# A change to a kernel

A Trainium2 kernel in Tile. Each change is traced through the code before it is run; then its result is given, and at the end why.

## The inputs

From the reference program:

~~~python
kernel_name = 'mk_xattn_ffn_d1_seqx_r4_fa3e8d'
~~~

The reference program's inputs, by name, type and shape:

~~~text
x: float32 [8, 256, 512]
fside_S2_0: float32 [256]
ctx_2048: float32 [8, 256, 512]
L0_xattn_k: float32 [32, 512]
L0_ffn_gate_w: float32 [8, 512]
L0_ffn_shared_wg: float32 [704, 512]
L0_ffn_shared_wu: float32 [704, 512]
L0_ffn_shared_wd: float32 [512, 704]
L0_ffn_exp_wg: float32 [8, 352, 512]
L0_ffn_exp_wu: float32 [8, 352, 512]
L0_ffn_exp_wd: float32 [8, 512, 352]
~~~

## The kernel

This version passes the check below. Parts that the changes do not touch are left out, as marked.

~~~python
from contextlib import ExitStack
import concourse.bass as bass
import concourse.tile as tile
from concourse import mybir
from concourse.masks import make_identity
from concourse._compat import with_exitstack
F32 = mybir.dt.float32
I32 = mybir.dt.int32
AF = mybir.ActivationFunctionType
ALU = mybir.AluOpType
AX = mybir.AxisListType
PE = mybir.EngineType.PE
P = 128
B, D, L = 8, 256, 512
NH = 8
H = D // NH
NT = 16
R = D // NT
NTOK = NT * P
NLB = L // P
NCHUNK = 4
TPC = NT // NCHUNK
TC = TPC * P
NEXP = 8
# ... lines 25 to 27 left out
NSF = 6
LAST = SFF % P
SEVEN = 3
HT = TC // 2
NGU = 2 * NLB * FF
NWD = len(F_TILES) * L
Q = 32
NQ = P // Q
# ... lines 36 to 38 left out
NPURE, NMIX, NCOND = 26, NEXP, 16
NSURE, NHALF = NPURE + NMIX, NMIX + NCOND
NBLK = NPURE + NHALF
HP = P // 2
SIN, SOUT = (0, 0, 1, 1), (0, 1, 1, 0)
BIN, BOUT = (1, 3, 0, 2), (0, 2, 1, 3)
# ... lines 45 to 49 left out
H9 = 10
# ... lines 51 to 55 left out
def tile_xattn_moe(
# ... lines 57 to 64 left out
    sgu: bass.AP,
# ... lines 66 to 69 left out
):
    nc = tc.nc
    V, G, A, T, S = nc.vector, nc.gpsimd, nc.scalar, nc.tensor, nc.sync
    ctx.enter_context(tc.manual_schedule())
    PS = bass.MemoryType.PSUM
    def pool(name, bufs=1, stack=ctx, **kw):
        return stack.enter_context(tc.tile_pool(name=name, bufs=bufs, **kw))
    shared_scope, conv_scope, ps_scope = ExitStack(), ExitStack(), ExitStack()
    const = pool("const")
    small = pool("small", 2)
# ... lines 80 to 86 left out
    def load_tile(t):
        if t < NT:
            x1[t] = cvp.tile([P, L], F32, tag="x1", name=f"x1_{t}")
            S.dma_start(out=x1[t], in_=xv[t])
            ctxT[t] = cvp.tile([P, NLB + 2, B, R], F32, tag="ctx", name=f"ctxT_{t}", bufs=CTXBUFS)
            S.dma_start(out=ctxT[t], in_=cT[t])
    def load_residual(t):
        if 0 <= t < NT:
            x2[t] = shp.tile([P, L], F32, tag="x2", name=f"x2_{t}", bufs=9)
            S.dma_start(out=x2[t], in_=x[t])
    def load_toeplitz(h):
        if h < H:
            tzs[h] = cvp.tile([P, NTZ], F32, tag="tz", name=f"tz_{h}", bufs=TZBUFS)
            S.dma_start(out=tzs[h], in_=toep[h])
# ... lines 101 to 106 left out
    A.activation(const.tile([P, 1], F32, name="table_first"), ones[:, :1], AF.Sqrt)
# ... lines 108 to 112 left out
    S.dma_start(out=skip_sb, in_=skip.partition_broadcast(P))
    gw_sb = const.tile([P, NLB, 32], F32, name="gw_sb")
    G.memset(gw_sb, 0.0)
    S.dma_start(out=gw_sb[:, :, :NEXP], in_=gwT.rearrange("(k p) e -> p k e", p=P))
# ... lines 117 to 133 left out
    def iota(name, n, step, mult, base=0, dtype=F32):
        t = const.tile([P, n], dtype, name=name)
        G.iota(
# ... lines 137 to 139 left out
            channel_multiplier=mult,
# ... lines 141 to 143 left out
    tokoff = iota("tokoff", NT, P, 1, base=-NTOK)
# ... lines 145 to 148 left out
    xv_d = [dram.tile([P, L], F32, name=f"xv_d{t}") for t in range(NT)]
# ... lines 150 to 154 left out
    S.dma_start(out=table.rearrange("(p c) f -> p (c f)", p=P), in_=zero[:, : 2 * NCOL])
    S.dma_start(out=xn_d[NTOK:, :], in_=zero)
    S.dma_start(out=out[NTOK:, :], in_=zero)
    entries = const.tile([P, NCHUNK, TPC, 2, 2], F32, name="entries")
    masks = []
    for n in range(2):
# ... lines 161 to 163 left out
        masks.append(const.tile([P, 2 * TPC + 1, NEXP], F32, name=f"mask{n}"))
        G.memset(masks[n], 0.0)
    wshd = shp.tile([P, NSF, L], F32, name="wshd")
    wst_d = [dram.tile([P, 14 * P], F32, name=f"wst_d{ft}") for ft in range(NSF - 1)]
    raw, ups = {}, {}
    def raw_load(ft):
        tag, n = ("hT", NSF * TC) if ft % 2 == 0 else ("tb", 4 * TC)
        whole = shp.tile([P, n], F32, tag=tag, name=f"raw_{ft}")
        raw[ft] = whole[:, : 14 * P]
        S.dma_start(out=raw[ft][:, : 8 * P], in_=sgu[:, ft * 8 * P : (ft + 1) * 8 * P])
    def raw_sums(ft):
        def q(n):
            return raw[ft][:, n * 2 * P : (n + 1) * 2 * P]
        G.tensor_tensor(q(4), q(2), q(3), ALU.add)
# ... lines 178 to 180 left out
    def raw_store(ft):
        S.dma_start(out=wst_d[ft], in_=raw.pop(ft))
    def load_up(n):
        if n >= NCHUNK * NSF:
            return
        c, ft = divmod(n, NSF)
        if c >= SEVEN and ft in (2, 3):
            if ft == 2:
                both = shp.tile([P, 2, 8, P], F32, tag="tb", name=f"wst_{c}")
                ups[n], ups[n + 1] = both[:, 0], both[:, 1]
            w = ups[n]
        else:
            w = ups[n] = shp.tile([P, 14, P], F32, tag="wst", name=f"wst_{c}_{ft}", bufs=2)
# ... lines 194 to 202 stand in the diff
        )
        for half in range(2):
            S.dma_start(
                out=wshd[half * LAST : (half + 1) * LAST, NSF - 1], in_=sd[(NSF - 1) * P :]
            )
    def stats(mv, n, src):
        st = small.tile([P, V.BN_STATS_DIM], F32, tag="st", name=f"st{n}")
        V.bn_stats(st, src)
        V.bn_aggr(mv, st)
    eps = const.tile([P, 1], F32, name="eps")
    G.memset(eps, EPS)
    def root(n, var, scale):
        r = small.tile([P, 1], F32, tag="rstd", name=f"rstd{n}", bufs=3)
        A.activation(r, var, AF.Sqrt, scale=scale, bias=eps)
        return r
    def sums_of(src, scratch, n):
        mean = small.tile([P, 1], F32, tag="mean", name=f"mean{n}")
        var = small.tile([P, 1], F32, tag="var", name=f"var{n}")
        A.activation(scratch, src, AF.Identity, accum_out=mean)
# ... lines 222 to 231 stand in the diff
        nb = small.tile([P, 1], F32, tag="nb", name=f"nb{n}", bufs=3)
        V.scalar_tensor_tensor(nb, mv[:, 0:1], -1.0, r, ALU.mult, ALU.mult)
        return r, nb
    def normed(xn, src, rb):
        A.activation(xn, src, AF.Identity, scale=rb[0], bias=rb[1])
    def transposed(dst, src, n):
        pt = ps_tp.tile([P, NLB, P], F32, tag="tp", name=f"pt{n}")
        for k in range(NLB):
            T.transpose(pt[:, k, :], src[:, k * P : (k + 1) * P], ident)
        A.copy(dst, pt)
    vT, convT, xfT, xn1, xn2 = {}, {}, {}, {}, {}
    def make_first_vT():
        vT[0] = cvp.tile([P, NLB, B, R], F32, tag="vT", name="vT_0")
        xn = xn1.pop(0)
# ... lines 246 to 249 left out
        first = BIN.index(0)
        for at in slice(first, first + 1), slice(0, first), slice(first + 1, NLB):
            A.copy(vT[0][:, at].rearrange("p k b r -> p k (b r)"), pt[:, at])
    def make_vT(t):
        vT[t] = cvp.tile([P, NLB, B, R], F32, tag="vT", name=f"vT_{t}")
        transposed(vT[t].rearrange("p k b r -> p k (b r)"), xn1.pop(t), f"v_{t}")
    xq = {}
    def quarters(key, rows_d):
        xq[key] = cvp.tile([P, NQ, P], F32, tag="xq", name=f"xq_{key[0]}{key[1]}", bufs=3)
        for q in range(NQ):
            S.dma_start(
                out=xq[key][q * Q : (q + 1) * Q],
                in_=rows_d[:, q * P : (q + 1) * P].rearrange("(c b) m -> b c m", b=Q),
            )
    def squares_T(dst, key):
        V.transpose(
            dst.rearrange("p k (c b) -> p c k b", b=Q),
            xq.pop(key).rearrange("p c (k a) -> p c k a", a=Q),
        )
    ahead = {}
    def first_sums(t):
        if t >= NT:
            return
        xn1[t] = cvp.tile([P, NQ, NLB, Q], F32, tag="xn1", name=f"xn1_{t}", bufs=2)
        ahead[t] = sums_of(x1[t], xn1[t].rearrange("p s k a -> p (s k a)"), f"1_{t}")
# ... lines 275 to 284 stand in the diff
    def square_vT(t):
        vT[t] = cvp.tile([P, NLB, B, R], F32, tag="vT", name=f"vT_{t}")
        squares_T(vT[t].rearrange("p k b r -> p k (b r)"), ("v", t))
    def second_norm(t, rb):
        xn = cvp.tile([P, L], F32, tag="xn2", name=f"xn2_{t}", bufs=2)
        normed(xn, x2[t], rb)
        A.dma_start(out=xn_d[t * P : (t + 1) * P, :], in_=xn)
        if t < NT - 1:
            return
        xn2[t] = cvp.tile([P, NLB, NQ, Q], F32, tag="xn1", name="xn2_kqa", bufs=2)
        A.copy(xn2[t], xn.rearrange("p (q k a) -> p k q a", q=NQ, a=Q))
    def xfT_of(t):
        c, i = divmod(t, TPC)
        if i == 0:
            xfT[c] = shp.tile([P, NLB, TPC, P], F32, tag="xfT", name=f"xfT_{c}", bufs=2)
        return xfT[c][:, :, i, :]
    def square_xfT(t):
        squares_T(xfT_of(t), ("f", t))
    def make_xfT(t):
        transposed(xfT_of(t), xn2.pop(t).rearrange("p k q a -> p (k q a)"), f"f_{t}")
# ... lines 305 to 308 left out
    def make_kv(h):
        if h >= H:
# ... lines 311 to 313 left out
        for mb in range(NLB):
            at = BIN.index(mb)
            G.tensor_tensor(
                kv[:, at],
                vT[t][:, at, :, cols].unsqueeze(2).to_broadcast([P, B, NH, NH]),
                ctxT[t][:, at, :, cols].unsqueeze(3).to_broadcast([P, B, NH, NH]),
                ALU.mult,
            )
        kvs[h] = kv
        if h >= H9:
            ks = rows.tile([P, L], F32, tag="xg", name=f"ks_{h}")
            flat = kv.rearrange("p k b j i -> p k (b j i)")
            G.tensor_tensor(ks, flat[:, BIN.index(0)], flat[:, BIN.index(1)], ALU.add)
            td = cvp.tile([P, 2, P], F32, tag="td", name=f"td_{h}", bufs=2)
# ... lines 328 to 334 stand in the diff
            ks, td = kss.pop(h)
            same = ps_tp.tile([P, L], F32, tag="tp", name=f"same_{h}")
        pss = {
            n: ps_acc.tile([P, 2, B, NH, NH], F32, tag="acc", name=f"cv_{h}_{n}")
            for n in ((1, 0) if nine else (0, 1))
        }
        places = [BOUT.index(lb) for lb in range(NLB)]
        banks = [pss[n // 2][:, n % 2].rearrange("p b j i -> p (b j i)") for n in places]
        half = slice(0, HP), slice(HP, P)
        whole = slice(0, P)
        others = [0, 1, 1, 2] if nine else [0, 1, 2, 3]
        total = [[n + 1 + (half_of != SOUT[lb]) for half_of in range(2)] for lb, n in enumerate(others)]
        left = [list(n) for n in total]
        def product(lb, w, x, cols=whole):
            here = [n for n in range(2) if cols.start <= n * HP < cols.stop]
            first = left[lb][here[0]] == total[lb][here[0]]
            for n in here:
                left[lb][n] -= 1
            return T.matmul(
                banks[lb][cols],
                lhsT=w,
                rhs=x,
                start=first,
                stop=all(left[lb][n] == 0 for n in here),
            )
        def of(at, n=2, rows=whole):
            return tz[rows, at * HP : (at + n) * HP]
        def diagonal():
            def corner(lb, same_in, same_out):
# ... lines 364 to 366 left out
                return product(lb, of(at, 1, half[n]), kv[half[n], BIN.index(lb)], cols)
            for lb in range(NLB):
                ins = corner(lb, False, False)
            for lb in range(NLB):
                corner(lb, True, True)
            tc.add_manual_dep(
                T.nop().ins,
                ins.ins.name,
                mybir.DependencyInfo(mybir.DependencyClass.Sync, mybir.DependencyReason.DATA),
                reason="two halves of the array add to one place of a bank",
# ... lines 377 to 381 left out
        elif not nine:
            order = [None, (0, 2), (1, 2), (0, 1), (0, 3), (1, 3), (2, 3)]
        else:
            order = [(0, 1), (2, 3)]
            T.matmul(same, lhsT=of(TZ_AT[0, 2]), rhs=ks, start=True, stop=True)
            again, turned = [
                rows.tile([P, L], F32, tag="xg", name=f"{name}_{h}") for name in ("same", "turned")
            ]
            for n in range(2):
                A.copy(turned[half[n]], same[half[1 - n]])
            A.copy(again, same)
            boths[h] = {2: again, 3: turned}
        for pair in order:
            if pair is None:
                diagonal()
            else:
                mb, lb = pair
                product(lb, of(TZ_AT[pair]), kv[:, BIN.index(mb)])
# ... lines 400 to 405 stand in the diff
        t, cols = head_cols(h)
        if t not in convT:
            convT[t] = cvp.tile([P, NLB, B, R], F32, tag="conv", name=f"convT_{t}", bufs=2)
        for i, lb in enumerate(BOUT[2 * n : 2 * n + 2]):
            if lb in boths.get(h, ()):
                bank = ps[:, i].rearrange("p b j i -> p (b j i)")
                V.tensor_tensor(bank, bank, boths[h].pop(lb), ALU.add)
        prod = cvp.tile([P, 2 * B, NH, NH], F32, tag="prod", name=f"prod_{h}_{n}", bufs=1)
        two = slice(2 * n, 2 * n + 2)
        V.tensor_tensor(
            prod,
            ps.rearrange("p k b j i -> p (k b) j i"),
            ctxT[t][:, 2 + 2 * n : 4 + 2 * n, :, cols]
            .rearrange("p k b i -> p (k b) i")
            .unsqueeze(2)
            .to_broadcast([P, 2 * B, NH, NH]),
            ALU.mult,
        )
        V.tensor_reduce(
            convT[t][:, two, :, cols].rearrange("p k b j -> p (k b) j"), prod, AX.X, ALU.add
        )
    skips, sums = {}, {}
    BY_HEAD = "p k b (h i) -> p (k b h) i"
    def skip_products(h):
        if h >= H:
# ... lines 431 to 434 left out
        G.tensor_tensor(
# ... lines 436 to 438 left out
            ALU.mult,
        )
    def skip_sum(t):
        if t >= NT:
            return
        n = 2 * B * 2
        sums[t] = small.tile([P, 3 * n], F32, tag="w", name=f"w_{t}")
        V.tensor_reduce(
            sums[t][:, : 2 * n], skips[t].rearrange(BY_HEAD, i=NH), AX.X, ALU.add
        )
    def skip_turn(t):
        if t >= NT:
            return
        n = 2 * B * 2
        for half in range(2):
            A.copy(
                sums[t][half * HP : (half + 1) * HP, 2 * n :],
                sums[t][(1 - half) * HP : (2 - half) * HP, :n],
            )
    def skip_spread(t):
        if t >= NT:
            return
        G.tensor_tensor(
            skips[t].rearrange(BY_HEAD, i=NH),
            ctxT[t][:, 2:].rearrange(BY_HEAD, i=NH),
            sums.pop(t)[:, 2 * B * 2 :].unsqueeze(2).to_broadcast([P, NLB * B * 2, NH]),
            ALU.mult,
        )
    def add_skip(t):
        V.tensor_tensor(convT[t], convT[t], skips.pop(t), ALU.add)
# ... lines 469 to 474 left out
    def residual_squares(t):
        rt = rows.tile([P, NQ, NLB, Q], F32, tag="xT", name=f"rt_{t}", bufs=3)
        V.transpose(
            rt,
            convT[t].rearrange("p k b r -> p k (b r)").rearrange("p k (j b) -> p j k b", b=Q),
        )
        S.dma_start(out=cv_d[t], in_=rt.rearrange("p j k a -> p (j k a)"))
        rd = rows.tile([P, NQ, NLB, Q], F32, tag="xT", name=f"rd_{t}", bufs=3)
        for j in range(NQ):
            S.dma_start(
# ... lines 485 to 488 left out
    def add_residual(t):
# ... lines 490 to 492 left out
        V.tensor_tensor(x2[t], x2[t], res.pop(t), ALU.add)
    def add_residual_T(t):
        ps = res.pop(t).rearrange("p k (i a) -> p k i a", a=Q)
        v = x2[t].rearrange("p (i k a) -> p k i a", i=NQ, a=Q)
        V.tensor_tensor(v, v, ps, ALU.add)
    lg, plT, picks = {}, {}, {}
    scatters = []
    def route_logits(c):
# ... lines 501 to 509 left out
        lg[c] = small.tile([P, TC], F32, tag="lg", name=f"lg_{c}")
        A.copy(lg[c], pl)
# ... lines 512 to 518 left out
    def route_scores(c):
        logit = small.tile(shape, F32, tag="logit", name=f"logit_{c}")
        V.tensor_reduce(
# ... lines 522 to 524 left out
            ALU.add,
        )
        A.activation(plT[c][:, :, :NEXP], logit, AF.Sigmoid)
    def route_pick(c):
        def rt(name, s=shape, dtype=F32):
            return small.tile(s, dtype, tag=name, name=f"{name}_{c}")
        ps = plT.pop(c)
# ... lines 532 to 534 left out
        best = rt("best", [P, TPC])
        top, sel = [], []
        for n in range(2):
            src = left if n else score
            top.append(rt(f"top{n}", [P, TPC]))
            sel.append(rt(f"sel{n}"))
            V.tensor_reduce(top[n], src, AX.X, ALU.max)
            V.tensor_tensor(key, src, along(top[n]), ALU.is_equal)
            V.tensor_tensor(key, key, rank.unsqueeze(1).to_broadcast(shape), ALU.mult)
            V.tensor_reduce(best, key, AX.X, ALU.max)
            V.tensor_tensor(sel[n], key, along(best), ALU.is_equal)
            if n == 0:
                V.scalar_tensor_tensor(left, sel[0], -2.0, score, ALU.mult, ALU.add)
        second, den = pt(3, 1)[:, :, 0], ps[:, :, 3 * 32 + 1]
        V.tensor_reduce(second, left, AX.X, ALU.max)
        V.tensor_tensor(den, top[0], second, ALU.add)
        V.tensor_scalar(den, den, 1e-20, 1.0 / SCALE, ALU.add, ALU.mult)
        V.reciprocal(den, den)
        entry = entries[:, c]
        for n in range(2):
            V.tensor_tensor(entry[:, :, n, 1], top[n], den, ALU.mult)
        mask = masks[c % 2]
        V.tensor_tensor(key, key, along(best), ALU.is_equal)
        V.tensor_tensor(mask[:, TPC : 2 * TPC], sel[0], key, ALU.add)
        picks[c] = (sel, entry, mask)
    ranks = {}
    def route_ranks(c):
        _, _, mask = picks[c]
        ps = ps_tp.tile([P, TPC + 1, NEXP], F32, tag="tp", name=f"rk_{c}")
# ... lines 564 to 572 left out
    def route_places(c):
        def rt(name, s=shape, dtype=F32):
            return small.tile(s, dtype, tag=name, name=f"{name}_{c}")
        sel, entry, _ = picks.pop(c)
        ps = ranks.pop(c)
        pos = ps[:, :TPC]
        V.tensor_tensor(pos, pos, place.unsqueeze(1).to_broadcast(shape), ALU.add)
        V.tensor_tensor(place, place, ps[:, TPC], ALU.add)
        for n in range(2):
            at, to = rt("at"), rt(f"to{n}", [P, TPC], I32)
            V.tensor_tensor(at, pos, sel[n], ALU.mult)
            with nc.allow_low_precision(reason="whole numbers below 2**14"):
                V.tensor_reduce(to, at, AX.X, ALU.add)
            for i in range(TPC):
                ins = G.indirect_dma_start(
                    out=table,
                    out_offset=bass.IndirectOffsetOnAxis(ap=to[:, i : i + 1], axis=0),
# ... lines 590 to 594 left out
                tc.declare_no_dep(ins.ins, group="table", reason="no two rows have one place")
                tc.add_to_no_dep_group("table", ins.ins)
                scatters.append(ins)
    hTs, tbs = {}, {}
    owed = []
    def token_sums(c, engine):
        tb = tbs[c] = shp.tile([P, 4, 2, HT], F32, tag="tb", name=f"tb_{c}")
        b11, b12, b21, b22 = [
            xfT[c][:, k : k + 2].rearrange("p k i t -> p k (i t)")[:, :, n : n + HT]
            for k in (0, 2)
            for n in (0, HT)
        ]
        t1, t2, t3, t4 = [tb[:, n] for n in range(4)]
        engine.tensor_tensor(t1, b12, b11, ALU.subtract)
# ... lines 609 to 615 stand in the diff
            hTs[c] = shp.tile([P, NSF, TC], F32, tag="hT", name=f"hT_{c}")
        pair = ps_acc.tile([P, 2, TC], F32, tag="acc", name=f"gu_{c}_{ft}")
        first, second = slice(0, HT), slice(HT, TC)
# ... lines 619 to 682 stand in the diff
        rhs = [xfT[c][:, k].rearrange("p i t -> p (i t)") for k in range(NLB)]
        pair = ps_acc.tile([P, 2, TC], F32, tag="acc", name=f"gu_{c}_{ft}")
        def product(n):
            ps = pair[:, n]
            for k in range(NLB):
                T.matmul(
                    ps, lhsT=w7[:, n * NLB + k], rhs=rhs[k], start=(k == 0), stop=(k == NLB - 1)
                )
            return ps
        if ft < NSF - 1:
            w = P
            g, u = product(0), product(1)
        else:
            w = LAST
            g = product(0)
            u = g[w:]
# ... lines 699 to 704 stand in the diff
                V.tensor_tensor(hTs[c][:, ft, :], sg, u, ALU.mult)
                return
            for half in range(2):
                V.tensor_tensor(
                    by_half(hTs[c][half * w : (half + 1) * w, ft], half),
                    by_half(sg[:w], half),
                    by_half(u, half),
                    ALU.mult,
                )
        owed.append(rest)
    def by_half(a, half):
        return a.rearrange("p (i h t) -> p i h t", h=2, t=P)[:, :, half]
# ... lines 717 to 724 stand in the diff
        ps = both[-1][:, i % 2]
        for ft in range(NSF - 1):
            T.matmul(
                ps,
                lhsT=hTs[c][:, ft, i * P : (i + 1) * P],
                rhs=wshd[:, ft, :],
                start=(ft == 0),
                stop=False,
            )
        pair.append((t, ps))
        if i % 2 == 0:
            return
        for half, (tt, pp) in enumerate(pair):
            at = slice(half * LAST, (half + 1) * LAST)
            j = tt - c * TPC
            T.matmul(
                pp,
                lhsT=hTs[c][at, NSF - 1, j * P : (j + 1) * P],
                rhs=wshd[at, NSF - 1, :],
# ... lines 744 to 746 left out
        ready = pair[:]
        pair.clear()
        def rest():
            for tt, pp in ready:
                V.tensor_tensor(x2[tt], pp, x2[tt], ALU.add)
                S.dma_start(out=out[tt * P : (tt + 1) * P, :], in_=x2[tt])
        owed.append(rest)
    def down_steps(c, i, n):
        for j in range(i, i + n):
            down_step(c, j)
    steps = []
    for c in range(NCHUNK):
# ... lines 759 to 767 stand in the diff
        V.tensor_tensor(place, place, base, ALU.subtract)
        counts = small.tile([P, TC], F32, tag="lg", name="counts")
        full = counts[:, : NEXP * CPE].rearrange("p (e i) -> p e i", i=CPE)
        V.tensor_tensor(
            full,
            place.unsqueeze(2).to_broadcast([P, NEXP, CPE]),
            thresh.unsqueeze(1).to_broadcast([P, NEXP, CPE]),
            ALU.is_gt,
        )
        nblk = g("nblk", [P, NEXP])
        V.tensor_reduce(nblk, full, AX.X, ALU.add)
        V.tensor_scalar_max(nblk, nblk, 1.0)
        ends = g("ends", [P, 2 * NEXP])
        V.tensor_copy(ends[:, 0:1], nblk[:, 0:1])
        for e in range(1, NEXP):
            V.tensor_tensor(ends[:, e : e + 1], ends[:, e - 1 : e], nblk[:, e : e + 1], ALU.add)
        gap = g("gap", [P, NEXP])
        V.tensor_scalar(gap, nblk, -1.0, float(CPE), ALU.mult, ALU.add)
# ... lines 786 to 795 left out
        with nc.allow_low_precision(reason="whole numbers below 8"):
            V.tensor_reduce(ek, past[:, :, : NEXP - 1], AX.X, ALU.add)
        V.tensor_tensor(past, past, gap.unsqueeze(1).to_broadcast(full_k), ALU.mult)
        col = g("col", [P, NPURE])
        V.tensor_reduce(col, past, AX.X, ALU.add)
        V.tensor_tensor(col, col, blockno, ALU.add)
# ... lines 802 to 804 left out
    def half_experts(nblk, ends):
        odd = g("odd", [P, NEXP])
        V.scalar_tensor_tensor(odd, nblk, -float(P), place, ALU.mult, ALU.add)
        V.tensor_scalar(odd, odd, float(HP), None, ALU.is_gt)
        V.tensor_scalar(ends[:, :NEXP], ends[:, :NEXP], 2.0, None, ALU.mult)
        V.tensor_scalar(nblk, nblk, 2.0, None, ALU.mult)
        begin = g("begin", [P, 1])
        V.tensor_scalar_max(begin, ends[:, NEXP - 1 : NEXP], 2.0 * NPURE)
        for e in range(NEXP):
            at = NEXP + e
            V.tensor_tensor(
                ends[:, at : at + 1],
                ends[:, at - 1 : at] if e else begin,
                odd[:, e : e + 1],
                ALU.add,
            )
        skip_by = g("skip_by", [P, 2 * NEXP])
        most = NEXP - 1
        V.tensor_scalar(skip_by[:, :NEXP], nblk, -1.0, float(HALVES), ALU.mult, ALU.add)
        V.tensor_tensor(skip_by[:, NEXP:-1], skip_by[:, :most], nblk[:, 1:], ALU.add)
        V.tensor_tensor(skip_by[:, NEXP:-1], skip_by[:, NEXP:-1], odd[:, :most], ALU.subtract)
        turn = skip_by[:, most:NEXP]
        V.tensor_scalar(turn, turn, nblk[:, 0:1], ends[:, most:NEXP], ALU.add, ALU.add)
        V.tensor_scalar(turn, turn, begin, -float(HALVES * NEXP), ALU.subtract, ALU.add)
        V.memset(skip_by[:, -1:], 4096.0)
        segs = [P, NHALF, 2 * NEXP]
        past = small.tile([P, TC], F32, tag="lg", name="past_half")[:, : NHALF * 2 * NEXP]
# ... lines 832 to 838 left out
        V.tensor_tensor(past, past, skip_by.unsqueeze(1).to_broadcast(segs), ALU.mult)
        half = g("half", [P, NHALF])
        V.tensor_reduce(half, past, AX.X, ALU.add)
        V.tensor_tensor(half, half, halfno, ALU.add)
# ... lines 843 to 850 left out
        with nc.allow_low_precision(reason="whole numbers below 8"):
            V.tensor_reduce(eh, past[:, :, : NEXP - 1], AX.X, ALU.add)
        any_half = g("any_half", [P, 2, NHALF])
        for n in range(2):
            V.tensor_scalar(any_half[:, n], half, float(-n), lane2, ALU.add, ALU.is_equal)
# ... lines 856 to 860 left out
    def load_table():
        tab = const.tile([P, P, 2], F32, name="tab")
        second, first = slice(HP, P), slice(0, HP)
        by_block = table.rearrange("(k b) f -> k b f", b=P)
        most = P - 16
        for p0, p1, to, k0, half in (
            (0, P, first, 0, second),
            (0, most, second, 1, first),
            (most, P - 1, second, most + 1, first),
            (P - 1, P, second, 0, first),
        ):
            ins = S.dma_start(out=tab[p0:p1, to], in_=by_block[k0 : k0 + p1 - p0, half])
            for s in scatters:
                tc.add_manual_dep(
                    ins.ins,
                    s.ins.name,
# ... lines 877 to 879 left out
                    reason="the table's rows come from all of them",
# ... lines 881 to 884 left out
    gate = g("gate", [P, NBLK])
    def lay_rows(to, ps, name, at=slice(0, P)):
        spare = g(name, [P, to.shape[1]])
        V.tensor_scalar(spare[at], ps, 0.0, lane[at], ALU.is_equal, ALU.mult)
        V.scalar_tensor_tensor(to, ps, float(NTOK), spare[at], ALU.add, ALU.add)
    def slots(tab, pick):
        ps = ps_tp.tile([P, 2, NPURE], F32, tag="tp", name="slots_ps")
# ... lines 892 to 894 left out
        V.tensor_copy(gate[:, :NPURE], ps[:, 1, :])
    def half_slots(any_half, first_half):
        ps = ps_tp.tile([P, 3, NHALF], F32, tag="tp", name="halves_ps")
# ... lines 898 to 907 left out
        for at, f, to in ((1, 0, 0), (1, 1, 1), (0, 0, 2)):
            T.matmul(
                ps[halves[at], to, :NMIX],
# ... lines 911 to 915 left out
        for n, m in enumerate((NHALF, NMIX)):
            at, cols = halves[n], slice(NPURE, NPURE + m)
            lay_rows(row[at, cols], ps[at, 0, :m], f"spare_{n}", at)
            V.tensor_copy(gate[at, cols], ps[at, 1, :m])
        lay_rows(second_row, ps[halves[0], 2, :NMIX], "spare_2", halves[0])
    def first_of_all(t):
        mv = small.tile([P, V.BN_AGGR_DIM], F32, tag="mv", name=f"mvp_{t}")
        stats(mv, f"p_{t}", x1[t])
        xn1[t] = cvp.tile([P, L], F32, tag="xn1", name=f"xn1_{t}", bufs=2)
        r = root(f"p_{t}", mv[:, 1:2], 1.0)
        V.reciprocal(r, r)
        V.tensor_scalar(xn1[t], x1.pop(t), mv[:, 0:1], r, ALU.subtract, ALU.mult)
    first_of_all(0)
    warm = ps_acc.tile([P, 2, L], F32, tag="acc", name="warm")[:, 0, : 2 * P]
    def fill(n):
        for _ in range(n):
# ... lines 932 to 934 left out
    fill(FILL)
    make_kv(0)
    first_of_all(1)
    make_kv(1)
    skip_products(0)
    skip_products(1)
    lane2 = iota("lane2", 1, 0, 2)
    blockno = iota("blockno", NPURE, 1, 0)
    halfno = iota("halfno", NHALF, 1, 0, base=2 * NPURE)
    thresh = iota("thresh", CPE, P, 0, base=P)
    expert_thresh = iota("expert_thresh", NEXP - 1, HALVES, 0, base=HALVES)
# ... lines 946 to 960 stand in the diff
    def step():
        nonlocal done
        _, f, *a = next(todo)
        f(*a)
        done += 1
    for h in range(H):
        t, odd = divmod(h, 2)
        load_toeplitz(h + 2)
        if not odd:
            load_tile(t + 3)
# ... lines 971 to 1008 stand in the diff
                residual_squares(t - 1)
            if t + 1 < NT:
                square_vT(t + 1)
            if t > 1 and not picks_here:
                square_xfT(t - 2)
        if picks_here:
            route_pick(c)
        if c >= 0 and r == 4:
            route_places(c)
# ... lines 1018 to 1028 stand in the diff
        if odd:
            skip_spread(t)
        make_kv(h + 2)
        skip_products(h + 2)
        for f, ft in raw_plan.get(h, ()):
            if f is not raw_load:
                f(ft)
        if r == 0 and 0 <= c < SEVEN:
# ... lines 1037 to 1047 stand in the diff
            if r == 1:
                route_T(c)
            if r == 3:
                route_ranks(c)
    last_t, last_c = NT - 1, NCHUNK - 1
    settle()
    add_skip(last_t)
    square_xfT(last_t - 1)
    step()
    residual_T(last_t)
    settle()
    add_residual(last_t)
    mv = small.tile([P, V.BN_AGGR_DIM], F32, tag="mv", name="mv_last")
    stats(mv, "2_last", x2[last_t])
    second_norm(last_t, rstd_of(mv, "_last"))
# ... lines 1063 to 1067 left out
    for e in range(NEXP):
        S.dma_start(out=wgu_sb[:, e], in_=egu[e])
    step()
    assert done == len(steps) - NSF - TPC - 1
    route_logits(last_c)
    settle()
# ... lines 1074 to 1077 left out
    settle()
# ... lines 1079 to 1084 left out
    settle()
    for n in range(4):
        step()
        settle()
# ... lines 1089 to 1091 left out
    settle()
# ... lines 1093 to 1095 left out
    def send_late():
        while late:
            send, *half = late.pop()
# ... lines 1099 to 1102 left out
    def gather(b):
        n = rows_in(b)
        own = rows if b < NSURE else spare
        picked = own.tile([P, L], F32, tag="picked", name=f"picked_{b}", bufs=2 if b < NSURE else 1)
# ... lines 1107 to 1115 left out
        S.dma_start(out=picked_d, in_=picked[:n])
        picked_ds[b] = picked_d
    def bring(b):
        n, picked_d = rows_in(b), picked_ds.pop(b)
        xgs[b] = (rows if b < NSURE else spare).tile([P, NQ, P], F32, tag="xg", name=f"xg_{b}")
        for q in range(NQ):
            S.dma_start(
# ... lines 1123 to 1125 left out
    def load_ek(b):
        i = b - NPURE
        e = nc.values_load(
            ek[0:1, b : b + 1] if i < 0 else eh[0:1, i : i + 1], engines=[PE], min_val=0,
            max_val=NEXP - 1 if i >= 0 else min(b, NEXP - 1),
            skip_runtime_bounds_check_because="an expert is a count of at most seven",
        )
        eks[b] = [(slice(0, P if i < 0 else HP), e)]
        if 0 <= i < NMIX:
            eks[b].append((slice(HP, P), i))
    def weights(sb, b, e, at, n):
        most = NEXP if b >= NPURE else min(b + 1, NEXP)
        w = sb[:, :most].rearrange("p e f -> p (e f)")
        at = e * sb.shape[2] + at
        return w[:, at : at + n] if isinstance(e, int) else w[:, bass.ds(at, n)]
    def block_T(b):
        own = (rows, 3) if b < NSURE else (spare, 1)
        nq = rows_in(b) // Q
        xTs[b] = own[0].tile([P, NLB, NQ, Q], F32, tag="xT", name=f"xT_{b}", bufs=own[1])
        V.transpose(
            xTs[b][:, :, :nq].rearrange("p k c b -> p c k b"),
            xgs.pop(b)[:, :nq].rearrange("p c (k a) -> p c k a", a=Q),
# ... lines 1148 to 1159 left out
    for k in range(TPC):
        step()
        settle()
# ... lines 1163 to 1168 left out
    def load_wd(e):
# ... lines 1170 to 1172 left out
        S.dma_start(
            out=wde[:, 0:2, :], in_=ed[e, 0 : 2 * P].rearrange("(t p) d -> p t d", p=P)
        )
        S.dma_start(out=wde[: FF - 2 * P, 2, :], in_=ed[e, 2 * P : FF])
# ... lines 1177 to 1185 left out
    def block_up(k, last):
        n = rows_in(k)
        ps = (ps_b if k < NSURE else ps_spare).tile([P, 2, L], F32, tag="up", name=f"up_{k}")
# ... lines 1189 to 1199 left out
        A.activation(hk[:n], ps[:n, 0, :FF], AF.Silu)
        xTs.pop(k)
        if not last:
            V.tensor_tensor(hk[:n], hk[:n], ps[:n, 1, :FF], ALU.mult)
            hs[k] = hk
            return
        hp = blk.tile([P, NF, NQ, Q], F32, tag="hp", name=f"hp_{k}", bufs=1)
        for q0, q1, n in ((0, NQ - 1, NF), (NQ - 1, NQ, NF - 1)):
            squares = slice(q0 * NF * Q, (q0 * NF + (q1 - q0) * n) * Q)
            V.tensor_tensor(
# ... lines 1210 to 1212 left out
                ALU.mult,
            )
        hs[k] = hp
    def last_hT(k):
        hp = hs.pop(k).rearrange("p t q a -> p (t q a)")
        pt = ps_y.tile([P, NF, P], F32, tag="dn", name=f"hT_ps_{k}")
        hT = blk.tile([P, NF, NQ, Q], F32, tag="hT", name=f"hTb_{k}")
        for ft, (f0, fw) in enumerate(F_TILES):
            T.transpose(pt[:fw, ft], hp[:, f0 : f0 + fw], ident)
        A.copy(hT[:, : NF - 1].rearrange("p t c b -> p t (c b)"), pt[:, : NF - 1])
        V.tensor_copy(hT[:fw, NF - 1].rearrange("p c b -> p (c b)"), pt[:fw, NF - 1])
        hTb[k] = hT
    def block_hT(k):
        hk = hs.pop(k)
# ... lines 1227 to 1237 left out
    def block_down(k):
        if k < NSURE:
            ps = ps_y.tile([P, L], F32, tag="dn", name=f"y_{k}")
        else:
            ps = ps_spare.tile([P, 2, L], F32, tag="up", name=f"y_{k}")[:, 0]
        hT = hTb.pop(k)
        for ft, (_, fw) in enumerate(F_TILES):
# ... lines 1245 to 1252 left out
        y = (blk if k < NSURE else spare).tile([P, L], F32, tag="y", name=f"ys_{k}", bufs=4 if k < NSURE else 1)
        n = rows_in(k)
        A.activation(y[:n], ps[:n], AF.Copy, scale=gate[:n, k : k + 1])
        def send(at, index, col):
            G.indirect_dma_start(
# ... lines 1258 to 1265 left out
                compute_op=ALU.add,
            )
        send(eks[k][0][0], row, k)
        if len(eks[k]) > 1:
            late.append((send, slice(HP, P), second_row, k - NPURE))
    more = nc.values_load(
        used[0:1, 0:1], min_val=2 * NPURE, max_val=2 * NPURE + NHALF,
        skip_runtime_bounds_check_because="the rows fill at most so many halves",
# ... lines 1274 to 1307 left out
def _orders():
    import numpy as np
    l = np.arange(L).reshape(NLB, 2, HP)
    ins = [l[mb, ::-1] if SIN[mb] else l[mb] for mb in BIN]
    outs = [l[lb, ::-1] if SOUT[lb] else l[lb] for lb in BOUT]
    ins, outs = [np.concatenate(o).reshape(L) for o in (ins, outs)]
    return ins, outs, outs.reshape(NLB, NQ, Q).transpose(1, 0, 2).reshape(L)
def _laid_out(a):
# ... lines 1316 to 1318 left out
    ins, outs, rows = _orders()
# ... lines 1320 to 1324 left out
    ins, outs = np.argsort(rows)[ins], np.argsort(rows)[outs]
    lag = np.arange(HP)[None, :] - np.arange(HP)[:, None]
    padded = np.concatenate([np.zeros((H, P), np.float32), a["L0_xattn_k"]], axis=1)
# ... lines 1328 to 1334 left out
    x = a["x"].reshape(B, NT, R, L).transpose(1, 0, 2, 3).reshape(NT, P, L)
    c = a["ctx_2048"].reshape(B, NT, R, L)
    c = np.concatenate([c[..., ins], c[..., outs[2 * P :]]], axis=-1).reshape(B, NT, R, NLB + 2, P)
# ... lines 1338 to 1343 left out
    sgu = np.concatenate([w.transpose(1, 0, 2).reshape(P, -1) for w in cols], axis=1)
# ... lines 1345 to 1349 left out
    return {
        "x": x,
        "xv": x[..., ins],
# ... lines 1353 to 1356 left out
        "sgu": sgu,
# ... lines 1358 to 1361 left out
def kernel(**inputs):
# ... lines 1363 to 1368 left out
    for name, a in given.items():
        a = _np.ascontiguousarray(a)
        arrays[f"in_{name}_dram"] = a
        args.append(
            nc.dram_tensor(
# ... lines 1374 to 1376 left out
    args.append(nc.dram_tensor("out_0_dram", (NTOK + P, L), F32, kind="ExternalOutput").ap())
# ... lines 1378 to 1380 left out
    o = r.results[0]["out_0_dram"][:NTOK, _np.argsort(_orders()[2])].reshape(NT, B, R, L)
    return _np.ascontiguousarray(o.transpose(1, 0, 2, 3)).reshape(B, D, L)
~~~

## The check

Each version is built for the chip and then run in the instruction-level simulator with its race detector on. The run must end, and the outputs must be finite and agree with the reference within bounds. A version can fail by a data race, a semaphore race, a deadlock, NaN or inf, wrong values, a read of memory that it has not written, or a refusal by the build. The simulator fills memory that was never written with NaN and refuses most reads of bytes that still belong to an earlier tile. Tile gives a tile its slot at its first write; tiles of one tag take their slots in the order in which the code first writes them, while other ready work may be reordered; a deadlock over slots is found when the kernel is built.

## Change 1, to the kernel above

~~~diff
--- before.py
+++ after.py
@@ -194,9 +194,11 @@
         flat = w.rearrange("p n m -> p (n m)")
         if ft == NSF - 1 or c >= SEVEN:
             m = (8 if ft < NSF - 1 else 4) * P
-            A.dma_start(out=flat[:, :m], in_=sgu[:, ft * 8 * P : ft * 8 * P + m])
+            (S if c < SEVEN else A).dma_start(
+                out=flat[:, :m], in_=sgu[:, ft * 8 * P : ft * 8 * P + m]
+            )
         else:
-            A.dma_start(out=flat, in_=wst_d[ft])
+            S.dma_start(out=flat, in_=wst_d[ft])
     def load_shared():
         S.dma_start(
             out=wshd[:, : NSF - 1], in_=sd[: (NSF - 1) * P].rearrange("(t p) d -> p t d", p=P)
@@ -222,10 +224,10 @@
         A.mul(mean, mean, -1.0 / L)
         A.activation(scratch, src, AF.Square, bias=mean, accum_out=var)
         return mean, var
-    def bias_of(n, mean, r):
+    def bias(n, mean, r, sign):
         nb = small.tile([P, 1], F32, tag="nb", name=f"nb{n}", bufs=3)
-        A.mul(nb, mean, r)
-        return r, nb
+        V.tensor_scalar(nb, mean, r, sign, ALU.mult, ALU.mult)
+        return nb
     def rstd_of(mv, n):
         r = root(n, mv[:, 1:2], 1.0)
         V.reciprocal(r, r)
@@ -275,10 +277,13 @@
     def first_root(t):
         mean, var = ahead[t]
         ahead[t] = mean, root(f"1_{t}", var, 1.0 / L)
-    def first_norm(t):
+    def first_bias(t):
         mean, r = ahead.pop(t)
         V.reciprocal(r, r)
-        rb = bias_of(f"1_{t}", mean, r)
+        rb = r, bias(f"1_{t}", mean, r, 1.0)
+        ahead[t] = rb
+    def first_norm(t):
+        rb = ahead.pop(t)
         xn = xn1.pop(t)
         normed(xn, x1.pop(t).rearrange("p (k s a) -> p s k a", s=NQ, a=Q), rb)
         A.dma_start(out=xv_d[t], in_=xn.rearrange("p s k a -> p (s k a)"))
@@ -328,7 +333,7 @@
             tb = tzs[h][:, : 4 * P].rearrange("p (n m q) -> p n m q", n=2, m=2)
             G.tensor_tensor(td, tb[:, :, 0], tb[:, :, 1], ALU.subtract)
             kss[h] = ks, td
-    def conv_products(h):
+    def conv_products(h, between=None):
         kv, tz = kvs.pop(h).rearrange("p k b j i -> p k (b j i)"), tzs.pop(h)
         nine = h >= H9
         if nine:
@@ -400,6 +405,8 @@
         if nine:
             product(3, td[:, 0], kv[:, BIN.index(0)])
             diagonal()
+            if between:
+                between()
             product(2, td[:, 1], kv[:, BIN.index(1)])
         return pss
     def weigh(h, n, ps):
@@ -609,7 +616,8 @@
         engine.tensor_tensor(t2, b22, t1, ALU.subtract)
         engine.tensor_tensor(t4, b21, t2, ALU.subtract)
         engine.tensor_tensor(t3, b22, b12, ALU.subtract)
-    def seven_step(c, ft):
+    begun = {}
+    def begin_seven(c, ft):
         n = c * NSF + ft
         w = ups.pop(n)
         if ft == 0:
@@ -619,64 +627,75 @@
         p11, p12, p21, p22 = [pair[:, n, at] for n in range(2) for at in (first, second)]
         g = shp.tile([P, TC], F32, tag="g", name=f"g_{c}_{ft}", bufs=2)
         u = hTs[c][:, ft, :]
+        tb = tbs[c]
         def rhs(k, at):
             return xfT[c][:, k : k + 2].rearrange("p k i t -> p k (i t)")[:, :, at]
-        tb = tbs[c]
-        copied, others = [], []
-        for i, (ps, a, b, copy) in enumerate((
-            (p22, 0, rhs(0, first), g[:, first]),
-            (p12, 4, tb[:, 0], u[:, second]),
-            (p22, 5, tb[:, 1], g[:, second]),
-            (p11, 1, rhs(2, first), None),
-            (p12, 6, rhs(2, second), None),
-            (p21, 3, tb[:, 3], None),
-            (p22, 2, tb[:, 2], u[:, first]),
-        )):
-            bank = ps is p11 or ps is p12
+        products, copied = {0: [], 1: []}, {0: [], 1: []}
+        def free_of(ins, others):
+            for other in others:
+                tc.declare_no_dep(ins.ins, other.ins, reason="it is of the other bank")
+        def product(bank, ps, a, x, start=False):
             for k in range(2):
                 ins = T.matmul(
                     ps,
                     lhsT=w[:, 2 * a + k],
-                    rhs=b[:, k],
-                    start=i < 2 and k == 0,
+                    rhs=x[:, k],
+                    start=start and k == 0,
                     stop=k == 1,
                     skip_group_check=True,
                 )
-                for other, c_ins in copied:
-                    if other is not bank:
-                        tc.declare_no_dep(ins.ins, c_ins.ins, reason="the copy reads the other bank")
-                if i > 4:
-                    others.append(ins)
-            if i == 3:
-                load_up(n + 1)
-                if n == SEVEN * NSF - 1:
-                    load_up(n + 3)
-                    load_up(n + 4)
-            if copy is not None:
-                copied.append((bank, A.copy(copy, ps)))
-            if i == 6:
-                others.append(copied[-1][1])
-        def rest():
+                free_of(ins, copied[1 - bank])
+                products[bank].append(ins)
+        def copy(bank, to, ps):
+            ins = A.copy(to, ps)
+            free_of(ins, products[1 - bank])
+            copied[bank].append(ins)
+        def front():
+            product(1, p22, 0, rhs(0, first), True)
+            product(0, p12, 4, tb[:, 0], True)
+        def front_copies():
+            copy(1, g[:, first], p22)
+            copy(0, u[:, second], p12)
+        def back():
+            product(1, p22, 5, tb[:, 1])
+            copy(1, g[:, second], p22)
+            product(0, p11, 1, rhs(2, first))
+            product(0, p12, 6, rhs(2, second))
+            product(1, p21, 3, tb[:, 3])
+            product(1, p22, 2, tb[:, 2])
+            copy(1, u[:, first], p22)
+        def gate():
+            load_next(n)
             ins = V.tensor_tensor(pair[:, 0], pair[:, 0], g, ALU.add)
-            for i in others:
-                tc.declare_no_dep(ins.ins, i.ins, reason="it is of the other bank")
+            free_of(ins, products[1] + copied[1])
             silu = A.activation(g, pair[:, 0], AF.Silu)
-            ins = V.tensor_tensor(pair[:, 1], pair[:, 1], u, ALU.add)
-            tc.declare_no_dep(ins.ins, silu.ins, reason="it reads the other bank")
-            V.tensor_tensor(u, pair[:, 1], g, ALU.mult)
-        owed.append(rest)
+            def up():
+                ins = V.tensor_tensor(pair[:, 1], pair[:, 1], u, ALU.add)
+                free_of(ins, [silu])
+                V.tensor_tensor(u, pair[:, 1], g, ALU.mult)
+            return up
+        return front, front_copies, back, gate
+    def is_seven(c, ft):
+        return c < SEVEN and ft < NSF - 1
+    def seven_step(c, ft):
+        if (c, ft) not in begun:
+            begun[c, ft] = begin_seven(c, ft)
+            begun[c, ft][0]()
+            begun[c, ft][1]()
+        _, _, back, gate = begun.pop((c, ft))
+        back()
+        owed.append(gate)
+    def load_next(n):
+        most = SEVEN * NSF - 1
+        for m in {most: (n + 2, n + 3, n + 4), most + 1: (n + 4,), most + 2: (n + 4,)}.get(
+            n, (n + 2,) if n < most else ()
+        ):
+            load_up(m)
     def up_step(c, ft):
-        if c < SEVEN and ft < NSF - 1:
+        if is_seven(c, ft):
             seven_step(c, ft)
             return
         n = c * NSF + ft
-        if c < SEVEN:
-            load_up(n + 1)
-            if n == SEVEN * NSF - 1:
-                load_up(n + 3)
-                load_up(n + 4)
-        elif ft in (1, 2):
-            load_up(n + 3)
         w7 = ups.pop(n)
         if ft == 0:
             hTs[c] = shp.tile([P, NSF, TC], F32, tag="hT", name=f"hT_{c}")
@@ -699,6 +718,7 @@
         sg = shp.tile([P, TC], F32, tag="g", name=f"sg_{c}_{ft}", bufs=2)
         A.activation(sg[:w], g[:w], AF.Silu if c < SEVEN else AF.Sigmoid)
         def rest():
+            load_next(n)
             if c >= SEVEN:
                 V.tensor_tensor(sg[:w], sg[:w], g[:w], ALU.mult)
             if ft < NSF - 1:
@@ -717,8 +737,6 @@
     pair, both = [], []
     def down_step(c, i):
         settle()
-        if c == SEVEN - 1 and i == 0:
-            load_up(SEVEN * NSF + 1)
         t = c * TPC + i
         if i % 2 == 0:
             both.append(ps_acc.tile([P, 2, L], F32, tag="acc", name=f"dn_{t}"))
@@ -759,9 +777,13 @@
         steps += [(8 * c + 11, up_step, c, ft) for ft in range(NSF)]
         n = 2 if c < NCHUNK - 2 else 1
         steps += [(8 * c + 11, down_steps, c, i, n) for i in range(0, TPC, n)]
+    def settle_first():
+        later = [f() for f in owed]
+        owed.clear()
+        return [f for f in later if f]
     def settle():
-        while owed:
-            owed.pop(0)()
+        for f in settle_first():
+            f()
     def g(name, s, dtype=F32):
         return const.tile(s, dtype, name=name)
     def block_experts():
@@ -946,15 +968,15 @@
     first_block = iota("first_block", NEXP, CPE, 0, base=-1)
     G.memset(first_block[:, 0:1], float(P - 1))
     raw_plan = {
-        2: [(raw_load, 0)],
-        3: [(raw_load, 1), (raw_sums, 0)],
-        4: [(raw_store, 0), (raw_sums, 1)],
-        5: [(raw_store, 1), (raw_load, 2)],
-        6: [(raw_load, 3), (raw_sums, 2)],
-        7: [(raw_store, 2), (raw_sums, 3)],
-        8: [(raw_store, 3), (raw_load, 4)],
-        9: [(raw_sums, 4)],
-        10: [(raw_store, 4)],
+        1: [(raw_load, 0)],
+        2: [(raw_load, 1), (raw_sums, 0)],
+        3: [(raw_store, 0), (raw_sums, 1)],
+        4: [(raw_store, 1), (raw_load, 2)],
+        5: [(raw_load, 3), (raw_sums, 2)],
+        6: [(raw_store, 2), (raw_sums, 3)],
+        7: [(raw_store, 3), (raw_load, 4)],
+        8: [(raw_sums, 4)],
+        9: [(raw_store, 4)],
     }
     todo = iter(steps)
     done = 0
@@ -971,38 +993,77 @@
             load_residual(t - 1)
         elif t == NT - 1:
             load_residual(t)
-        if h == 9:
+        if h == 13:
             load_shared()
         for f, ft in raw_plan.get(h, ()):
             if f is raw_load:
                 f(ft)
         c, r = divmod(h - 10, 8)
-        settle()
-        if c >= 0 and r == 2:
+        nine, picks_here = h >= H9, c >= 0 and r == 2
+        ready = done < h - 10 + h // (H - 1) and steps[done][0] <= h
+        between = copies = None
+        if ready and steps[done][1] is up_step and is_seven(*steps[done][2:]):
+            def between(at=steps[done][2:]):
+                begun[at] = begin_seven(*at)
+                begun[at][0]()
+            def copies(at=steps[done][2:]):
+                begun[at][1]()
+        later = settle_first()
+        if picks_here:
             route_scores(c)
-        if odd and t + 2 < NT:
-            first_root(t + 2)
-        pss = conv_products(h)
-        if odd:
-            skip_turn(t)
-        if not odd:
-            first_sums(t + 2)
-        elif t + 2 < NT:
-            first_norm(t + 2)
-            quarters(("v", t + 2), xv_d[t + 2])
-        nine, picks_here = h >= H9, c >= 0 and r == 2
-        if not nine:
-            weigh(h, 0, pss[0])
-        if odd and t > 0:
+        def second_stats():
             add_residual(t - 1)
             mv = small.tile([P, V.BN_AGGR_DIM], F32, tag="mv", name=f"mv_{h}")
             stats(mv, f"2_{t}", x2[t - 1])
-            rt = root(f"2_{t}", mv[:, 1:2], 1.0)
-            V.reciprocal(rt, rt)
-            nb = small.tile([P, 1], F32, tag="nb", name=f"nb2_{t}", bufs=3)
-            V.tensor_scalar(nb, mv[:, 0:1], rt, -1.0, ALU.mult, ALU.mult)
-            second_norm(t - 1, (rt, nb))
+            return mv
+        def second_bias(mv, r):
+            V.reciprocal(r, r)
+            return r, bias(f"2_{t}", mv[:, 0:1], r, -1.0)
+        def put_second(rb):
+            second_norm(t - 1, rb)
             quarters(("f", t - 1), xn_d[(t - 1) * P : t * P, :])
+        def put_first():
+            first_norm(t + 2)
+            quarters(("v", t + 2), xv_d[t + 2])
+        ahead_too = t + 2 < NT
+        if not odd:
+            for f in later:
+                f()
+            pss = conv_products(h, between)
+            first_sums(t + 2)
+            if copies:
+                copies()
+        elif nine:
+            mv = second_stats()
+            if ahead_too:
+                first_root(t + 2)
+            r2 = root(f"2_{t}", mv[:, 1:2], 1.0)
+            for f in later:
+                f()
+            if ahead_too:
+                first_bias(t + 2)
+            rb2 = second_bias(mv, r2)
+            pss = conv_products(h, between)
+            if ahead_too:
+                put_first()
+            if copies:
+                copies()
+            put_second(rb2)
+            if r == 3:
+                square_xfT(t - 2)
+            skip_sum(t)
+            skip_turn(t)
+        else:
+            first_root(t + 2)
+            pss = conv_products(h)
+            skip_turn(t)
+            first_bias(t + 2)
+            put_first()
+        if not nine:
+            weigh(h, 0, pss[0])
+        if odd and t > 0 and not nine:
+            mv = second_stats()
+            put_second(second_bias(mv, root(f"2_{t}", mv[:, 1:2], 1.0)))
         if not odd and t > 0:
             add_skip(t - 1)
             if t - 1 in SQUARES:
@@ -1018,11 +1079,9 @@
         if nine:
             weigh(h, 1, pss[1])
             weigh(h, 0, pss[0])
-            if picks_here:
-                square_xfT(t - 2)
         else:
             weigh(h, 1, pss[1])
-        if not odd:
+        if not odd and not nine:
             skip_sum(t)
         if h == 0:
             make_vT(1)
@@ -1037,11 +1096,13 @@
             token_sums(c, G)
         if h == 10:
             load_up(0)
+            load_up(1)
         if c >= 0 and r == 1:
             route_logits(c)
-        while done < h - 10 + h // (H - 1) and steps[done][0] <= h:
+        while ready:
             settle()
             step()
+            ready = done < h - 10 + h // (H - 1) and steps[done][0] <= h
         if not odd and t > 0 and t - 1 not in SQUARES:
             residual_T(t - 1)
         if c >= 0:
~~~

### Trace

1. Hunks in order.
- `load_up`: the "wst" loads for `c < SEVEN` move from queue A to S.
- `bias_of` becomes `bias`, a V `tensor_scalar` with a sign, tag "nb" (bufs 3).
- `first_norm` is split into `first_bias` and `first_norm`.
- `conv_products` gains a `between()` hook after `diagonal()`.
- `seven_step` is split into front, front_copies, back, gate, up. It touches "acc", "g", "hT", "tb". `free_of` now also frees copies from the other bank's products.
- `load_next` replaces the inline loads, runs two ahead, and is called from `gate` and `rest`.
- `down_step` loses `load_up(19)`.
- `settle_first` defers the `up` closures.
- `raw_plan` moves one head earlier.
- Main loop: `load_shared` at h=13, `ready` computed early, norms reordered, `square_xfT` and `skip_sum` moved, `load_up(1)` at h=10.

2. Step timing. The steps per chunk are 6 up plus 2 down for c=0,1 and 6 plus 4 for c=2,3, 36 in all. `done < h - 10` gives one step per head from h=11.
- Steps 0..7 run at h=11..18 and 8..15 at h=19..26. (2,0)..(2,3) run at h=27..30.
- At h=31 the bound is 22, so (2,4) and (2,5) both run. The second is not a seven step.
- After the loop, one more `step()` precedes the assert, whose target is 36-6-4-1=25. The rest sit in lines left out, and the loop count is unchanged.

3. Is every weight loaded once before its `ups.pop`? With `most`=17:
- h=10 loads 0 and 1. n<17 loads n+2, so 2..18.
- n=17 loads 19, 20, 21. n=18 loads 22, n=19 loads 23.
- All 24 appear once. `load_next(n)` runs at the settle after step n.
- `begin_seven(0,1)` at h=12 needs 1, loaded at h=10. (0,2) at h=13 needs 2, loaded by gate(0,0) at the top of h=12.
- Slot 2 reuses slot 0, whose readers (`front` and `back`, h=11) are traced earlier. Load 22 follows the readers of 18, and 23 those of 19.
- Loads 20 and 21 take "tb" after (2,4)'s products are traced. No pop misses and no slot cycle forms.

4. `wst_d[0..4]` are stored at h=3,4,6,7,9, before `load_up(0)` at h=10. They are DRAM pool tiles, so the store-to-load order is a tracked dependency whatever the queue.
- raw_0 loads at h=1 and is stored at h=3. raw_2 ("hT") loads at h=4. raw_1 is stored at h=4 ahead of raw_3 at h=5. raw_4 loads at h=7 after store 2 at h=6.
- `token_sums(0)` takes "tb" at h=10, after raw_3's store at h=7.
- `wshd` loads at h=13, and its first read is the down step at h=17.

5. Signs. `mean` from `sums_of` is already multiplied by `-1.0 / L`, so sign 1.0 reproduces `A.mul(nb, mean, r)`. The second bias is mean·r·(-1), as before. One fp32 pointer and one immediate match the removed V line in form, and `mean` and `r` both start at partition 0.

6. "acc" slots. At h=12 `pss[1]` and `pss[0]` are live, and `between` writes pair (0,1).
- The previous pair (0,0) is released by `up`, traced in `later` before `conv_products` in both the even and the odd branch. Three tiles are live at most.
- The size of `ps_acc` is left out. Each tile is 4 KiB, two banks, so three tiles take six banks and leave two for "tp".
- First-write order: `product(0..)` and `product(2..)` for pairs (0,1),(2,3) go to lb=1 (place 2, `pss[1]`) and lb=3 (`pss[1]`). `diagonal` then writes lb=0 in `pss[0]`. The pair follows, although the third slot may still belong to the previous head's `pss[0]`.
- That tile's `weigh` is traced in the previous head, so the wait ends. With only two slots, PE's front would wait on `weigh(h,1)`, which needs `pss[1]`, complete after `diagonal`, and not `pss[0]`. V's queue ahead of it then matters, and that count cannot be formed from the printed lines.

7. "hT" at ft=0. `hTs[1]` is first written by `copy(0, u[:, second], p12)` at h=19. Readers of `hTs[0]` are the down matmuls of h=18, traced earlier. At h=11 the front reads `tbs[0]` (h=10) and `xfT[0]`, whose last tile must be written by then, which step 8 tests.

8. `square_xfT` coverage. Even heads run `square_xfT(t-2)` for t>1 unless `picks_here`.
- xfT[0] tile 3 is written at h=10 (t=5), before the front at h=11.
- Picks fall at h=12,20,28, that is t=6,10,14. The deferred call now runs at h=13,21,29, where r=3, odd, with the same t, so tiles 4, 8, 12 are still written.
- For h<10, c<0, and the odd non-nine branch has no such call.
- "xq" has 3 slots. At h=11 come v7 and f4. At h=12 `square_vT(7)` is correct only if v7 exists: `quarters(("v", t+2))` at h=11 (t=5) gives v7, and h=12 squares v7, freeing it.
- At h=13, v8 and f5 join f4, three live, and f4 is then squared. It fits exactly.
- "xfT" has bufs 2: chunk 2 begins at h=21, after chunk 0's last read at h=16.

9. Skip chain for nine heads. `skip_sum(t)` now runs at the odd head, before `skip_turn` and `skip_spread`. At h=9 (odd, not nine) the sum came from h=8. At h=10 none runs, and h=11 supplies `sums[5]`. `skip_products` for both heads of t were traced two heads earlier. `add_skip(t)` follows at the next even head.

10. PSUM written bits. The Trainium skill's "PSUM — Partial Sum Buffer" page states that a start matmul clears the bits of its whole bank on the quadrants it writes.
- Bank 1: p22 starts, and p21 later overwrites. Bank 0: p12 starts, and p11 overwrites.
- `product(2, td[:, 1], ...)` between front and back writes `pss[0]`, a different tile and bank. The product order is unchanged, so the values agree.

11. Removed edges.
- `copy(1, g first)` is freed from the p12 products and keeps its edge to the p22 products.
- `copy(0, u second)` keeps its edge to p12.
- In `back`, p22 (a=5) keeps its edge to both its bank's copy. p11 and p12 keep the edge to `copy(0)`.
- `copy(1, g second)` is freed from the front bank-0 products only, and the p11/p12 products are freed from it.
- Gate's add is freed from `copied[1]`, which now includes both copies into `g`. The add reads `g`.
- The passing code's `others` held only products i>4 and the last copy (into `u`). The copies at i=0 and i=2, into `g[:, first]` and `g[:, second]`, kept their edges.

12. Does anything else order the add after `A.copy(g[:, second], p22)`?
- The add waits on the bank-0 products and on `copy(0)`. That copy follows the `g[:, first]` copy on A, so waiting on it plausibly covers the first half.
- The `g[:, second]` copy comes later. The bank-0 products p11 and p12 are freed from it. Of the instructions before the add, only p21 and p22 (a=2) wait on it, and the add is freed from `products[1]`.
- Earlier V work between `back` (end of h=11) and gate (top of h=12): `residual_T` is even-head only, and of the route calls there `route_T` needs c≥0 with r=1 (lines left out, PE) and `route_ranks` r=3. At even heads with r=2, 4, 6, no printed V instruction lies between `step()` and `settle_first`.
- `load_next` is on S and orders nothing for V. A's write of `g[:, second]` and V's read have no edge.

13. Forecast. The build should succeed on the printed counts, and the arithmetic is unchanged. The fault is `free_of(ins, products[1] + copied[1])` in `gate`, which drops the write-to-read edge on SBUF tile `g`. The simulator should report a data race at the first seven steps. A read of unwritten bytes ranks second, only if V outruns the copy.

Verdict before the run: it fails with a data race (chance of passing: 7 in 100).

### Result

The version failed with a data race.

~~~text
RaceCondition: Single-core race (core 0)
READ(g_0_0_1032) without proper synchronization with prior op WRITE(g_0_0_1032) which is Activation instruction #80, but this READ is only synchronized with Activation instructions through #74.
Prior Instruction I-1087 : ACT TensorCopy wait:S[PE_49]>=260 out=[dt.float32@g_0_0_1032_set+256:[[512, 128], [1, 256]]] in=[dt.float32@gu_0_0_1031_set+768:[[1024, 128], [1, 256]]]  update:S[Activation_49]++1
Current Instruction I-1112 : DVE TensorTensor wait:S[PE_49]>=264 out=[dt.float32@gu_0_0_1031_set:[[1024, 128], [1, 512]]] in=[dt.float32@gu_0_0_1031_set:[[1024, 128], [1, 512]], dt.float32@g_0_0_1032_set:[[512, 128], [1, 512]]] op=AluOpType.add  update:S[DVE_49]++1
~~~

## Trying a fix

Steps 12 and 13 found it: I-1087, Activation #80, is `copy(1, g[:, second], p22)`; I-1112 is the gate's add, covered only through #74. The repair must restore the edges from both `g` copies; only the third `copied[1]` entry, into `u`, may stay freed.

~~~diff
--- before.py
+++ after.py
@@ -668,5 +668,5 @@
             load_next(n)
             ins = V.tensor_tensor(pair[:, 0], pair[:, 0], g, ALU.add)
-            free_of(ins, products[1] + copied[1])
+            free_of(ins, products[1] + copied[1][2:])
             silu = A.activation(g, pair[:, 0], AF.Silu)
             def up():
~~~

When `gate` runs, `copied[1]` holds the copies into `g[:, first]`, `g[:, second]` and `u[:, first]`, in that order. The slice frees only the last, whose bank and tile the add does not touch, so the add waits for both writes of `g`. Both copies are traced before the gate, and neither waits for it, so no cycle forms. The remaining risk is a second race that stood later in the run, behind this first report. Chance of passing: 80 in 100.

The patched version passed the check.

The run confirms that the race is gone and that no second one stood behind it; the patched version was not run on a chip. The patch cures the fault, giving up only the add's overlap with `copy(1, g[:, second], p22)`. "must restore the edges from both `g` copies" is too strong: the `g[:, first]` copy comes earlier on ScalarE's in-order queue, so the later copy's edge covers it. The change's other hunks were not tested alone.

## Why change 1 failed

A declared no-dependency drops even a true write-to-read edge, whatever its reason string says; the code and the message show it. Before the change, the freed list held just one copy, into `u[:, first]`, so both writes of `g` kept their edges. The Trainium skill's "Trainium Architecture — The Big Picture" states that engines run in parallel and synchronize only through semaphores, so a chip could add stale bytes of `g[:, second]` (not run).

The trace in hindsight. Steps 11 and 12 decided it, naming the `g[:, second]` copy and the add.

Step 2, "one more `step()` precedes the assert", is false: two are printed. With 22 done in the loop they give 24, and the 25th lies in left-out lines. "The rest sit in lines left out" is false too: the loops over `range(4)` and `range(TPC)` print eight of them.

Step 12, "`load_next` is on S", is false for the gate of (2,4): it loads 18, where `c >= SEVEN`, on A.

Step 7 names only the down matmuls of h=18 as readers of `hTs[0]`; those of h=17 and the adds in `up` read it too, all of them traced before h=19. Step 11's "both its bank's copy" is one copy: when the p22 products with a=5 are issued, `copied[1]` holds only the copy into `g[:, first]`.

Step 6 misnames two calls: `product` takes `lb` first, so pairs (0,1) and (2,3) call `product(1, ...)` and `product(3, ...)`, not `product(0..)` and `product(2..)`; the tiles it names are right. Step 6 also rested on the left-out size of `ps_acc`; the patched version settles that no slot deadlock forms. Step 12 rested on the left-out `route_T`; the message settles that nothing there ordered the add after #80.

To carry over. When a change rebuilds the list passed to `tc.declare_no_dep`, check each member's reads and writes against those of the freed instruction. A pair in which one writes bytes that the other touches, or in which two engines meet in one PSUM bank and quadrant, may be freed only where something else orders it. A copy out of the other bank may write an SBUF tile that the instruction reads.
